# A change to a kernel

A Trainium2 kernel in raw Bass. Each change is traced through the code before it is run; then its result is given, and at the end why.

## The inputs

From the reference program:

~~~python
kernel_name = 'mk_flamingo_gated_d2_seqx_r8_72f58e'
~~~

The reference program's inputs, by name, type and shape:

~~~text
x: float32 [8, 128, 512]
ctx_4096: float32 [8, 128, 512]
mask_SxS2_bk0: bool [128, 128]
g_xattn: float32 [2]
g_ffn: float32 [2]
L0_ffn_lora_A: float32 [8, 16, 512]
L0_ffn_lora_B: float32 [8, 512, 16]
L0_ffn_W: float32 [512, 512]
L0_ffn_bias: float32 [512]
L0_ffn_lora_weights: float32 [8]
L1_xattn_w_q: float32 [512, 512]
L1_xattn_w_k: float32 [128, 512]
L1_xattn_w_v: float32 [128, 512]
L1_xattn_w_out: float32 [512, 512]
L1_ffn_A: float32 [64, 16, 512]
L1_ffn_B: float32 [64, 512, 16]
L1_ffn_Wr: float32 [64, 512]
~~~

## The kernel

This version passes the check below. Parts that the changes do not touch are left out, as marked.

~~~python
from contextlib import ExitStack
import numpy as np
import concourse.bass as bass
from concourse import mybir
F32 = mybir.dt.float32
BF16 = mybir.dt.bfloat16
F32R = mybir.dt.float32r
ALU = mybir.AluOpType
ACT = mybir.ActivationFunctionType
AX = mybir.AxisListType.X
B, S, D = 8, 128, 512
P = 128
C = D // P
PAIRS = B // 2
EPS = 1e-5
DELAYS = 9
TAKEN = -2.0 ** 127
# ... lines 18 to 23 stand in the diff
VW = DH + 1
SLOTS = (0, 1, 0), (0, 0, 1)
TOP_ROW = 3 * 32
STACK = TOP_ROW + 4
EXPERTS, TOPK, RANK = 64, 16, 16
KR = EXPERTS * RANK
KC = KR // P
def transform_matrices():
    t = np.arange(S)
    r = np.arange(S)
    re = r <= HALF
    k = np.where(re, r, r - HALF)
    a = 2 * np.pi * np.outer(k, t) / S
    cos, sin = np.cos(a), np.sin(a)
    sin[HALF] = 0.0
    fa = np.where(re[:, None], cos, -sin)
    w = np.where((k == 0) | (k == HALF), 1.0, 2.0)[:, None] / S
# ... lines 41 to 56 left out
MATS = list(transform_matrices())
def flamingo_kernel(nc, x, ctx_in, mask, mask_t, gates, w_base, lora_a, lora_b, lora_w, bias, wq, wk, wv, wo,
                    moe_a, moe_b, w_router, mats, parity, out):
    with ExitStack() as st:
        def sb(name, shape, dt=F32):
            return st.enter_context(nc.sbuf_tensor(name, shape, dt))
        def sem(name):
            return st.enter_context(nc.semaphore(name))
        def sems(name):
            return [sem(f"{name}{u}") for u in (0, 1)]
        X = sb("X", [P, B, D])
        stats = sb("stats", [P, B, 2])
        rstd = sb("rstd", [P, B])
        ident = sb("ident", [P, P])[:]
# ... lines 71 to 75 left out
        tg = sb("tg", [P, 4])
        WQ = sb("WQ", [P, 2, C, D], F32R)
        WK = sb("WK", [P, 2, C, P], F32R)
        WV = sb("WV", [P, 2, C, P], F32R)
        WO = sb("WO", [P, 2, C, D], F32R)
# ... lines 81 to 83 left out
        ctx_s = sb("ctx_s", [P, 2, D])
        xn = sb("xn", [P, 2, D])
# ... lines 86 to 90 left out
        def sb1(name, shape, dt=F32):
            return early.enter_context(nc.sbuf_tensor(name, shape, dt))
        M = sb1("M", [P, len(MATS), S])
        mat = {n: M[:, k, :] for k, n in enumerate(MATS)}
        W0 = sb1("W0", [P, C, D])
        W0p = sb1("W0p", [P, 2, C, D], F32R)
        xT2 = sb1("xT2", [P, 2, 2, C, P], F32R)
        xn2 = sb1("xn2", [P, 2, D])
        LA = sb1("LA", [P, D])
# ... lines 100 to 121 stand in the diff
        early.close()
        MA = sb("MA", [P, 2, C, KR], F32R)
        MB = sb("MB", [P, 2, KC, D], F32R)
        WR = sb("WR", [P, 2, C, EXPERTS], F32R)
        cT = sb("cT", [P, C, 2, 2, P], F32R)
# ... lines 127 to 129 left out
        qst = sb("qst", [P, 2, PAIRS_G, D], F32R)
# ... lines 131 to 133 left out
        att, aT = xn, xT
        ET = sb("ET", [P, 4, HPG, S])
# ... lines 136 to 142 left out
        rt = ctx_s[:, :, 5 * EXPERTS:5 * EXPERTS + 16].rearrange("p u (k e) -> p u k e", k=2)
        rs = ctx_s[:, :, 5 * EXPERTS + 16:5 * EXPERTS + 20]
        q_turn = nc.dram_tensor("q_turn", (P, 2, 2, HPG * S), F32, kind="Internal").ap()
        k_turn = nc.dram_tensor("k_turn", (P, 2, 2, 2 * S), F32, kind="Internal").ap()
        bank = st.enter_context(nc.psum_tensor("bank", [P, 8, D], F32))
        x_in, ctx_ld = [sem(f"x_in{b}") for b in range(B)], sems("ctx_ld")
        rest_in = sem("rest_in")
        mats_in, gate_in, mask_in = sem("mats_in"), sem("gate_in"), sem("mask_in")
        lora_in = sem("lora_in")
        attn_in, attn_high, x_spec_out = sem("attn_in"), sem("attn_high"), sem("x_spec_out")
        raw_in, raw_scaled, raw_high, raw_split = (sem(n) for n in ("raw_in", "raw_scaled", "raw_high", "raw_split"))
        consts_set, tanh_done, scaled = sem("consts_set"), sem("tanh_done"), sem("scaled")
        ready_bf = sem("ready_bf")
        bn_done = [sem(f"bn_done{p}") for p in range(4)]
        mv_done = [sem(f"mv_done{p}") for p in range(4)]
        stats_done = [sem(f"stats_done{p}") for p in range(4)]
        rstd_done = [sem(f"rstd_done{p}") for p in range(4)]
# ... lines 160 to 172 stand in the diff
        xT_high = [sem(f"xT_high{p}") for p in range(4)]
        xT_low = [sem(f"xT_low{p}") for p in range(4)]
        y_mm = sem("y_mm")
        cT_high, cT_low, q_mm, q_high, q_low, k_mm, v_mm, k_set, k_high, k_low, v_set = (
            sem(n) for n in ("cT_high", "cT_low", "q_mm", "q_high", "q_low", "k_mm", "v_mm", "k_set", "k_high", "k_low", "v_set"))
        ones_set = sem("ones_set")
        stacked, maxima_in = sems("stacked"), sems("maxima_in")
        q_away, k_away = sem("q_away"), sem("k_away")
        score_mm, row_max, mT_mm, mT_high, mT_low = (sem(n) for n in ("score_mm", "row_max", "mT_mm", "mT_high", "mT_low"))
        less_mm, probs, av_mm = (sem(n) for n in ("less_mm", "probs", "av_mm"))
        inv_den, att_set, aT_mm, aT_high, aT_low, o_mm = (
            sem(n) for n in ("inv_den", "att_set", "aT_mm", "aT_high", "aT_low", "o_mm"))
        r_mm, h_mm, r_top, r_less, r_top2, r_less2, r_neg, r_exp, r_kept, r_sum, r_inv, gate_set = (
            sem(n) for n in ("r_mm", "h_mm", "r_top", "r_less", "r_top2", "r_less2", "r_neg", "r_exp",
                             "r_kept", "r_sum", "r_inv", "gate_set"))
        hg_set, hT_mm, hT_high, hT_low, e_mm, stored = (
            sem(n) for n in ("hg_set", "hT_mm", "hT_high", "hT_low", "e_mm", "stored"))
        attn_weights = (wq, WQ), (wk, WK), (wv, WV), (wo, WO)
        N_ATTN = len(attn_weights)
        staged = [(w_router, WR, None, 1.0)]
# ... lines 193 to 199 stand in the diff
        MAX_BANKS = 8
        MAX_RING = *RING, *LESS_RING
        def max_bank(u, n):
            if u == 0 or n < MAX_FIRST:
# ... lines 204 to 214 left out
            return bank[:, (FIRST_BANK if first else AHEAD_BANK)[item, n], :]
        block = st.enter_context(nc.Block())
        @block.sync
        def _(sp):
# ... lines 219 to 253 stand in the diff
                    sp.dma_start(k_turn, kp[:].rearrange("p w u e n -> p w u (e n)").bitcast(F32)).then_inc(k_away, 16)
                if not after_group:
                    keys_away()
                sp.wait_ge(q_low, 2 * pair + 2)
                sp.dma_start(q_turn, qp[:].rearrange("p w u j n -> p w u (j n)").bitcast(F32)).then_inc(q_away, 16)
                if after_group:
                    keys_away()
                sp.wait_ge(q_away, 16 * pair + 16)
                for u in (0, 1):
                    if after_group:
                        after_group(u)
                    for slot, part in enumerate(SLOTS[0]):
                        sp.dma_start(qst[32 * slot:32 * slot + 32, u, :, :].bitcast(F32),
                                     q_turn.rearrange("(r p) w u n -> w u p r n", p=32)[part, u]).then_inc(stacked[u], 16)
                    if u == 0:
                        sp.wait_ge(k_away, 16 * pair + 16)
# ... lines 270 to 281 left out
            with sp.Fori(0, PAIRS - 1) as i:
                for u in (0, 1):
                    sp.wait_ge(cT_mm[u], i + 1)
                    sp.dma_start(ctx_s[:, u, :], ctx_in[2 * i + u + 2]).then_inc(ctx_ld[u], 16)
                maxima(i, 1)
                stack(i + 1, lambda u: sp.wait_ge(less_mm, STEPS * i + GROUPS * (u + 1)))
                maxima(i + 1, 0)
            maxima(PAIRS - 1, 1)
            with sp.Fori(0, PAIRS) as i:
                for u in (0, 1):
                    sp.wait_ge(x_new[3][u], i + 2)
                    sp.dma_start(out[2 * i + u], X[:, 2 * i + u, :]).then_inc(stored, 16)
            sp.wait_ge(stored, 16 * B)
        @block.gpsimd
        def _(pool):
            g = nc.gpsimd
            g.memset(zero_eps[:, 0:1], 0.0).then_inc(consts_set, 1)
# ... lines 299 to 321 stand in the diff
                src, parts, gate, factor = staged[n]
                w = raw[:, 0:src.shape[1] * src.shape[2]].rearrange("p (c n) -> p c n", c=src.shape[1])
                if n:
                    pool.wait_ge(raw_split, N_ATTN + n)
                pool.dma_start(w, src).then_inc(raw_in, 16)
                scales = sum(x[2] is not None for x in staged[:n])
                pool.wait_ge(raw_in, 16 * (n + 1))
                if gate is not None:
                    g.tensor_scalar(w, w, tg[:, gate:gate + 1], factor, ALU.mult, ALU.mult).then_inc(raw_scaled, 1)
                    pool.wait_ge(raw_scaled, scales + 1)
                g.tensor_copy(parts[:, 0], w).then_inc(raw_high, 1)
# ... lines 333 to 359 stand in the diff
            pool.wait_ge(x_new[0][1], PAIRS + 1)
# ... lines 361 to 367 stand in the diff
            for u in (0, 1):
                pool.wait_ge(x_new[1][u], PAIRS + 1)
            for n in range(len(staged)):
                split(n)
            with pool.Fori(0, PAIRS) as i:
                for u in (0, 1):
                    inverse_std(3, 2 * i + u, u)
        @block.scalar
        def _(act):
            a = nc.scalar
            act.dma_start(g_in[:], gates).then_inc(gate_in, 16)
            act.dma_start(ident, mats[:, MATS.index("ID"), :]).then_inc(rest_in, 16)
            act.wait_ge(gate_in, 16)
# ... lines 381 to 426 stand in the diff
                    act.wait_ge(xT_mm[2], 2 * pair + n + 1)
                    copy(xT3[:, :, 0, n, :], o.rearrange("p (c n) -> p c n", c=C)).then_inc(xT_high[2], 1)
                elif item == "c":
                    act.wait_ge(cT_mm[n], pair + 1)
                    copy(cT[:, :, 0, n, :], o.rearrange("p (c n) -> p c n", c=C)).then_inc(cT_high, 1)
                elif item == "q":
                    act.wait_ge(q_mm, 2 * pair + n + 1)
                    for u in (0, 1):
                        copy(qp[:, 0, u, 2 * n:2 * n + 2, :],
                             o.rearrange("p (j u n) -> p j u n", j=2, u=2)[:, :, u, :]).then_inc(q_high, 1)
                elif item == "k":
                    act.wait_ge(k_set, 2 * pair + 2)
                    copy(kp[:, 0, :, :, :], kf[:]).then_inc(k_high, 1)
            def turned_high(b, u):
                act.wait_ge(xT_mm[1], b + 1)
                copy(xT2[:, u, 0, :, :], bank[:, 6 + u, :]).then_inc(xT_high[1], 1)
# ... lines 443 to 502 left out
        def _(dve):
# ... lines 504 to 506 left out
            def token_stats(p, b, u):
                settle()
                v.bn_stats(bn[:, u, :], X[:, b, :]).then_inc(bn_done[p], 1)
# ... lines 510 to 513 left out
                v.tensor_tensor(stats[:, b, :], mv[:, u, :], zero_eps[:], ALU.add).then_inc(stats_done[p], 1)
            def low(dst, whole, high):
                return v.tensor_tensor(dst, whole, high.bitcast(F32), ALU.subtract)
            def normalise(p, b, u):
# ... lines 518 to 524 stand in the diff
                dve.wait_ge(bn_done[0], b + 1)
# ... lines 526 to 614 stand in the diff
            v.tensor_scalar(never[:], mask_u8[:], 0.0, TAKEN, ALU.is_equal, ALU.mult).then_inc(ready_bf, 1)
            def turned_low(b, u):
                dve.wait_ge(xT_high[1], b + 1)
                low(xT2[:, u, 1, :, :], bank[:, 6 + u, :], xT2[:, u, 0, :, :]).then_inc(xT_low[1], 1)
            def add_feed_forward(b, u, i):
                dve.wait_ge(x_bias, b + 1)
                dve.wait_ge(y_mm, b + 1)
                v.tensor_tensor(X[:, b, :], bank[:, 4 + u, :], x_plus_bias[u], ALU.add).then_inc(x_new[1][u], 1)
                dve.wait_ge(x_new[1][u], i + 2)
                token_stats(2, b, u)
            def ahead_low(pair, item, n):
# ... lines 626 to 632 left out
                elif item == "q":
                    dve.wait_ge(q_high, 4 * pair + 2 * n + 2)
                    js = slice(2 * n, 2 * n + 2)
                    for u in (0, 1):
                        last = low(qp[:, 1, u, js, :], o.rearrange("p (j u n) -> p j u n", j=2, u=2)[:, :, u, :],
# ... lines 638 to 803 left out
            experts_step(B - 2, 0, last_steps=True)
            turned_gated_low(B - 1, 1)
            add_experts(B - 1, 1)
        @block.tensor
        def _(pe):
            t = nc.tensor
            def mm(o, l, r, start=True, stop=True):
                return t.matmul(o, l, r, start=start, stop=stop)
            def mm3(o, l, r, start=True, stop=True):
                mm(o, l[0], r[0], start, False)
                mm(o, l[0], r[1], False, False)
                return mm(o, l[1], r[0], False, stop)
            def transposes(o, src):
                for c in range(C):
# ... lines 818 to 881 stand in the diff
            def feed_forward(b, u, i):
                pe.wait_ge(x_new[1][u], i + 1)
                pe.wait_ge(xT_low[1], b + 1)
                for c in range(C):
                    last = mm3(bank[:, 4 + u, :], [xT2[:, u, w, c, :] for w in (0, 1)],
                               [W0p[:, w, c, :] for w in (0, 1)], c == 0, c == C - 1)
                last.then_inc(y_mm, 1)
            turned(0, 0)
            pe.wait_ge(x_new[0][1], PAIRS + 1)
            pe.wait_ge(w0_low, C)
            def ahead_mm(pair, item, n, after_maxima=None):
                o = input_bank(pair, item, n)
                if item == "x":
                    pe.wait_ge(normed[2], 2 * pair + n + 1)
                    if after_maxima is not None:
# ... lines 897 to 905 left out
                elif item == "q":
# ... lines 907 to 909 left out
                    for j in (0, 1):
                        js = slice((2 * n + j) * P, (2 * n + j + 1) * P)
                        for c in range(C):
                            last = mm3(o[:, j * 2 * S:(j + 1) * 2 * S], [WQ[:, w, c, js] for w in (0, 1)],
                                       [xT3[:, c, w, :, :] for w in (0, 1)], c == 0, c == C - 1)
                    last.then_inc(q_mm, 1)
                elif item == "k":
                    pe.wait_ge(cT_low, 2 * pair + 2)
                    values_mm(o, 0)
                    for c in range(C):
                        last = mm3(o[:, 0:2 * S], [WK[:, w, c, :] for w in (0, 1)], [cT[:, c, w, :, :] for w in (0, 1)],
# ... lines 921 to 925 left out
            def values_mm(o, u):
                for c in range(C):
                    last = mm3(o[:, (2 + u) * S:(3 + u) * S], [cT[:, c, w, u, :] for w in (0, 1)],
# ... lines 929 to 944 left out
            def scores_for_max(i, u, banks):
                b = 2 * i + u
                for n in banks:
# ... lines 948 to 958 left out
                    for jl in (0, 1):
                        j = 2 * half + jl
                        last = mm(o[:, jl * 256:(jl + 1) * 256], qst[0:TOP_ROW, u, r, j * P:(j + 1) * P],
# ... lines 962 to 981 left out
            def attend(i, s):
# ... lines 983 to 986 left out
                for j in range(HPG):
                    at = (g % 4 * HPG + j) * VW
                    last = mm(bank[:, AV_BANK[g // 4], at:at + VW], ET[:, s % 4, j, :], vx[:, u, g, :])
# ... lines 990 to 997 left out
            def output_projection(i, u, chunks=range(C)):
                pe.wait_ge(aT_low, 2 * i + u + 1)
                for c in chunks:
                    last = mm3(bank[:, SPARE, :], [aT[:, u, w, c, :] for w in (0, 1)], [WO[:, w, c, :] for w in (0, 1)],
# ... lines 1002 to 1007 left out
            def router_mm(b, u):
                pe.wait_ge(xT_low[3], b + 1)
                for c in range(C):
                    last = mm3(bank[:, 4 * u + 1, 0:EXPERTS], [xT[:, u, w, c, :] for w in (0, 1)],
                               [WR[:, w, c, :] for w in (0, 1)], c == 0, c == C - 1)
                last.then_inc(r_mm, 1)
            def experts_in(b, u, i):
                pe.wait_ge(x_new[3][u], i + 1)
                for q in (0, 1):
                    for c in range(C):
                        last = mm3(bank[:, 4 * u + 2 + q, :], [xT[:, u, w, c, :] for w in (0, 1)],
# ... lines 1019 to 1066 left out
            def experts_out(b, u):
                for c in range(KC):
                    if c % C == 0:
                        pe.wait_ge(hT_low, 2 * b + c // C + 1)
                    last = mm3(bank[:, 4 * u + 2, :], [hT[u][:, w, c, :] for w in (0, 1)], [MB[:, w, c, :] for w in (0, 1)],
# ... lines 1072 to 1126 left out
~~~

## The check

Each version is built for the chip and then run in the instruction-level simulator with its race detector on. The run must end, and the outputs must be finite and agree with the reference within bounds. A version can fail by a data race, a semaphore race, a deadlock, NaN or inf, wrong values, a read of memory that it has not written, or a refusal by the build. The simulator fills memory that was never written with NaN and refuses most reads of bytes that still belong to an earlier tile.

## Change 1, to the kernel above

~~~diff
--- before.py
+++ after.py
@@ -18,6 +18,8 @@
 HALF = S // 2
 STAND_IN = -1.5 * 2.0 ** 127
 FILL = 7
+SETS = 3
+PICKS = 3 * C + 1
 HEADS, GROUPS, DH = 32, 8, 16
 HPG = HEADS // GROUPS
 PAIRS_G = GROUPS // 2
@@ -100,22 +102,20 @@
         LB = sb1("LB", [P, D])
         lw = sb1("lw", [P, 2])
         BI = sb1("BI", [P, D])
-        spectra = sb1("spectra", [P, 2, 4, D])
+        spectra = sb1("spectra", [P, SETS, 4, D])
         x_spec = sb1("x_spec", [P, 2, D])
         raw_attn = [sb1(f"raw_attn{n}", [P, C, w])[:] for n, w in enumerate((D, P, P))]
         raw_attn += [raw.rearrange("p (c n) -> p c n", c=C)]
-        products = sb1("products", [P, 2, 4, D])
-        B1s, B2s, C1s, C2s = ([spectra[:, u, k, :] for u in (0, 1)] for k in range(4))
-        spec = [[products[:, u, k, :] for k in range(4)] for u in (0, 1)]
+        corr_terms = sb1("corr_terms", [P, 2, 2, D])
+        delay_terms = sb1("delay_terms", [P, 4, D])
+        even_s = sb1("even_s", [P, D])
+        B1s, B2s, C1s, C2s = ([spectra[:, v, k, :] for v in range(SETS)] for k in range(4))
         x_plus_bias = [spectra[:, u, 0, :] for u in (0, 1)]
-        less = sb1("less", [P, 2, 2, C, S + FILL])
+        less = sb1("less", [P, 2, C, S + FILL])
         expc = sb1("expc", [P, 2, C, S])
-        kept = sb1("kept", [P, 2, C, S])
         wts = sb1("wts", [P, 2, C, S])
         wT = sb1("wT", [P, 2, D])
-        top9 = sb1("top9", [P, 2, C, DELAYS])
-        nxt = sb1("nxt", [P, 2, C, 8])
-        ninth = sb1("ninth", [P, 2, C, 8])
+        top16 = sb1("top16", [P, 2, C, 16])
         ntop = sb1("ntop", [P, 2, C])
         vals = sb1("vals", [P, 2, C, DELAYS])
         vsum = sb1("vsum", [P, 2, 2, C])
@@ -160,13 +160,14 @@
         normed = [sem(f"normed{p}") for p in range(4)]
         x_new = [sems(f"x_new{p}_") for p in range(4)]
         a_mm, cyc_mm, cT_mm = sem("a_mm"), sem("cyc_mm"), sems("cT_mm")
-        half_mm, cyc_twice, half_twice = sems("half_mm"), sems("cyc_twice"), sems("half_twice")
+        half_mm, cyc_twice, half_twice = sem("half_mm"), sems("cyc_twice"), sems("half_twice")
         cyc_out, half_out = sem("cyc_out"), sem("half_out")
-        corr_prod, corr_mm = sem("corr_prod"), sem("corr_mm")
-        top8, neg_top, less8, next8, ninth_set = (sem(n) for n in ("top8", "neg_top", "less8", "next8", "ninth_set"))
-        less9, kept_mask, vals_sub, vals_exp = (sem(n) for n in ("less9", "kept_mask", "vals_sub", "vals_exp"))
-        exp_c, vals_sum, inv_sum, w_built = (sem(n) for n in ("exp_c", "vals_sum", "inv_sum", "w_built"))
-        wt_mm, wt_out, we_mm, wo_mm, spec_prod, inv_mm = (sem(n) for n in ("wt_mm", "wt_out", "we_mm", "wo_mm", "spec_prod", "inv_mm"))
+        first_prod, corr_prod, corr_mm = sem("first_prod"), sem("corr_prod"), sem("corr_mm")
+        picked, neg_top, less8 = (sem(n) for n in ("picked", "neg_top", "less8"))
+        exp_kept, vals_sub, vals_exp = (sem(n) for n in ("exp_kept", "vals_sub", "vals_exp"))
+        exp_c, summed, w_built = (sem(n) for n in ("exp_c", "summed", "w_built"))
+        wt_mm, wt_out, we_mm, wo_mm, we_out, inv_mm = (sem(n) for n in ("wt_mm", "wt_out", "we_mm", "wo_mm", "we_out", "inv_mm"))
+        even_prod, odd_prod = sem("even_prod"), sem("odd_prod")
         lora_mm, lora_folded, w0_high, w0_low = (sem(n) for n in ("lora_mm", "lora_folded", "w0_high", "w0_low"))
         x_bias = sem("x_bias")
         xT_mm = [sem(f"xT_mm{p}") for p in range(4)]
@@ -193,7 +194,11 @@
         staged += [(moe_a[:, c:c + 2, :], MA[:, :, c:c + 2, :], None, 1.0) for c in range(0, C, 2)]
         staged += [(moe_b[:, c:c + 4, :], MB[:, :, c:c + 4, :], 3, 2.0) for c in range(0, KC, 4)]
         FIRST = {4: (("c", 0), ("c", 1), ("x", 0), ("x", 1)), 5: (("k", 0), ("q", 0), ("q", 1)), 6: (("v", 1),), 7: ()}
-        LORA_BANK = 3, 1, 2, 3
+        DELAYED_BANK, EVEN_BANK, ODD_BANK = 0, 1, 2
+        CORR_BANK = 4, 3
+        TURN_BANK, CYC_BANK, HALF_BANK = 5, 6, 7
+        LORA_BANK = CYC_BANK, HALF_BANK, CYC_BANK, HALF_BANK
+        LEAD = 3
         RING, INPUT_BANK, LESS_RING, AV_BANK, SPARE = (0, 1), 2, (3, 4), (5, 6), 7
         TURNED_MAX = INPUT_BANK, SPARE
         STEPS = 2 * GROUPS
@@ -219,35 +224,46 @@
             for u in (0, 1):
                 for p in range(4):
                     sp.sem_inc(x_new[p][u], 1)
+            def rows_in(b):
+                sp.dma_start(X[:, b, :], x[b]).then_inc(x_in[b], 16)
+            def context_in(b):
+                if b >= 2:
+                    sp.wait_ge(half_mm, b - 1)
+                sp.dma_start(ctx_s[:, b % 2, :], ctx_in[b % B]).then_inc(ctx_ld[b % 2], 16)
+            def both_halves(b):
+                v = b % SETS
+                sp.wait_ge(cyc_out, 2 * b + 2)
+                sp.dma_start(B1s[v][HALF + 1:S], B1s[v][1:HALF]).then_inc(cyc_twice[b % 2], 16)
+                sp.dma_start(B2s[v][1:HALF], B2s[v][HALF + 1:S]).then_inc(cyc_twice[b % 2], 16)
+                sp.dma_start(B2s[v][0:1], ctx_in[b, S - 1:S]).then_inc(cyc_twice[b % 2], 16)
+                sp.wait_ge(half_out, 2 * b + 2)
+                sp.dma_start(C1s[v][HALF:S], C1s[v][0:HALF]).then_inc(half_twice[b % 2], 16)
+                sp.dma_start(C2s[v][0:HALF], C2s[v][HALF:S]).then_inc(half_twice[b % 2], 16)
             sp.dma_start(M[:, 0:2, :], mats[:, 0:2, :]).then_inc(mats_in, 16)
-            for u in (0, 1):
-                sp.dma_start(ctx_s[:, u, :], ctx_in[u]).then_inc(ctx_ld[u], 16)
-                sp.dma_start(X[:, u, :], x[u]).then_inc(x_in[u], 16)
+            context_in(0)
+            rows_in(0)
+            rows_in(1)
+            context_in(1)
             sp.dma_start(M[:, 2:, :], mats[:, 2:, :]).then_inc(rest_in, 16)
-            def both_halves(b, u):
-                sp.wait_ge(cyc_out, 2 * b + 2)
-                sp.dma_start(B1s[u][HALF + 1:S], B1s[u][1:HALF]).then_inc(cyc_twice[u], 16)
-                sp.dma_start(B2s[u][1:HALF], B2s[u][HALF + 1:S]).then_inc(cyc_twice[u], 16)
-                sp.dma_start(B2s[u][0:1], ctx_in[b, S - 1:S]).then_inc(cyc_twice[u], 16)
-                sp.wait_ge(half_out, 2 * b + 2)
-                sp.dma_start(C1s[u][HALF:S], C1s[u][0:HALF]).then_inc(half_twice[u], 16)
-                sp.dma_start(C2s[u][0:HALF], C2s[u][HALF:S]).then_inc(half_twice[u], 16)
-            both_halves(0, 0)
-            sp.dma_start(X[:, 2, :], x[2]).then_inc(x_in[2], 16)
-            both_halves(1, 1)
-            for b in range(3, B):
-                sp.dma_start(X[:, b, :], x[b]).then_inc(x_in[b], 16)
+            rows_in(2)
+            both_halves(0)
+            context_in(2)
+            rows_in(3)
+            both_halves(1)
+            context_in(3)
+            rows_in(4)
+            rows_in(5)
+            both_halves(2)
+            context_in(4)
+            rows_in(6)
+            rows_in(7)
             for tile, src in (W0, w_base), (LA, lora_a), (LB, lora_b), (lw[:, 0:1], lora_w), (BI, bias):
                 sp.dma_start(tile[:], src).then_inc(lora_in, 16)
             for tile, src in (mask_u8[:, 0, :], mask), (mask_u8[:, 1, :], mask_t), (par[:], parity):
                 sp.dma_start(tile, src).then_inc(mask_in, 16)
-            with sp.Fori(0, PAIRS - 1) as i:
-                for u in (0, 1):
-                    sp.dma_start(ctx_s[:, u, :], ctx_in[2 * i + u + 2]).then_inc(ctx_ld[u], 16)
-                for u in (0, 1):
-                    both_halves(2 * i + u + 2, u)
-            for u in (0, 1):
-                sp.dma_start(ctx_s[:, u, :], ctx_in[u]).then_inc(ctx_ld[u], 16)
+            for b in range(LEAD, B):
+                both_halves(b)
+                context_in(b + 2)
             def stack(pair, after_group):
                 def keys_away():
                     sp.wait_ge(k_low, pair + 1)
@@ -299,23 +315,40 @@
             g.memset(zero_eps[:, 1:2], EPS).then_inc(consts_set, 1)
             g.memset(neg_half[:], -0.5).then_inc(consts_set, 1)
             g.memset(less[:], STAND_IN).then_inc(consts_set, 1)
-            g.memset(ninth[:], STAND_IN).then_inc(consts_set, 1)
-            pool.wait_ge(consts_set, 5)
+            pool.wait_ge(consts_set, 4)
             def inverse_std(p, b, u):
                 pool.wait_ge(stats_done[p], b + 1)
-                pool.wait_ge(consts_set, 5)
+                pool.wait_ge(consts_set, 4)
                 g.tensor_tensor(rstd[:, bass.ds(b, 1)], stats[:, b, 1:2], neg_half[:], ALU.pow).then_inc(rstd_done[p], 1)
-            def correlation_products(b, u, i):
-                pool.wait_ge(x_spec_out, b + 1)
-                pool.wait_ge(cyc_twice[u], 48 * i + 48)
-                for n, Bs in enumerate((B1s[u], B2s[u])):
-                    g.tensor_tensor(spec[u][n], x_spec[:, u, :], Bs, ALU.mult).then_inc(corr_prod, 1)
+            def normalise_early(b):
+                inverse_std(0, b, b % 2)
+                pool.wait_ge(rstd_done[0], b + 1)
+                pool.wait_ge(a_mm, b - 1)
+                g.tensor_scalar(xn[:, b % 2, :], X[:, b, :], stats[:, b, 0:1], rstd[:, b:b + 1],
+                                ALU.subtract, ALU.mult).then_inc(normed[0], 1)
+            def correlation_products(b):
+                pool.wait_ge(x_spec_out, b - 1)
+                pool.wait_ge(cyc_twice[b % 2], 48 * (b // 2) + 48)
+                pool.wait_ge(corr_mm, b - 1)
+                for n, Bs in enumerate((B1s, B2s)):
+                    g.tensor_tensor(corr_terms[:, b % 2, n, :], x_spec[:, b % 2, :], Bs[b % SETS], ALU.mult).then_inc(corr_prod, 1)
+            def even_products(b):
+                pool.wait_ge(we_out, b + 1)
+                if b:
+                    pool.wait_ge(inv_mm, b)
+                for n, Bs in enumerate((B1s, B2s)):
+                    g.tensor_tensor(delay_terms[:, n, :], even_s[:], Bs[b % SETS], ALU.mult).then_inc(even_prod, 1)
+            def attention_split(n):
+                parts = attn_weights[n][1]
+                pool.wait_ge(attn_high, n + 1)
+                g.tensor_tensor(parts[:, 1], raw_attn[n], parts[:, 0].bitcast(F32), ALU.subtract).then_inc(raw_split, 1)
+            def base_low(c):
+                pool.wait_ge(w0_high, c + 1)
+                g.tensor_tensor(W0p[:, 1, c, :], W0[:, c, :], W0p[:, 0, c, :].bitcast(F32), ALU.subtract).then_inc(w0_low, 1)
             for b in (0, 1):
                 inverse_std(0, b, b)
-            correlation_products(0, 0, 0)
-            correlation_products(1, 1, 0)
-            for b in range(2, B):
-                inverse_std(0, b, b % 2)
+            for b in (2, 3):
+                normalise_early(b)
             for n, (src, _) in enumerate(attn_weights):
                 pool.dma_start(raw_attn[n], src).then_inc(attn_in, 16)
             def split(n):
@@ -333,27 +366,29 @@
                 pool.wait_ge(raw_high, n + 1)
                 g.tensor_tensor(parts[:, 1], w, parts[:, 0].bitcast(F32), ALU.subtract).then_inc(raw_split, 1)
             pool.wait_ge(tanh_done, 1)
-            pool.wait_ge(lora_in, 16 * 5)
-            g.tensor_scalar(lw[:, 1:2], lw[:, 0:1], tg[:, 1:2], 2.0, ALU.mult, ALU.mult).then_inc(scaled, 1)
-            pool.wait_ge(scaled, 1)
-            g.tensor_scalar(LB[:], LB[:], lw[:, 1:2], 1.0, ALU.mult, ALU.mult).then_inc(scaled, 1)
-            g.tensor_scalar(W0[:], W0[:], tg[:, 1:2], 1.0, ALU.mult, ALU.mult).then_inc(scaled, 1)
-            g.tensor_scalar(BI[:], BI[:], tg[:, 1:2], 1.0, ALU.mult, ALU.mult).then_inc(scaled, 1)
-            with pool.Fori(0, PAIRS - 1) as i:
-                for u in (0, 1):
-                    b = 2 * i + u
-                    pool.wait_ge(inv_mm, b + 1)
-                    correlation_products(b + 2, u, i + 1)
-                    inverse_std(1, b, u)
-            pool.wait_ge(attn_in, 16 * N_ATTN)
-            g.tensor_scalar(raw_attn[3], raw_attn[3], tg[:, 2:3], 1.0, ALU.mult, ALU.mult).then_inc(scaled, 1)
-            for n, (_, parts) in enumerate(attn_weights):
-                pool.wait_ge(attn_high, n + 1)
-                g.tensor_tensor(parts[:, 1], raw_attn[n], parts[:, 0].bitcast(F32), ALU.subtract).then_inc(raw_split, 1)
-            inverse_std(1, B - 2, 0)
-            for c in range(C):
-                pool.wait_ge(w0_high, c + 1)
-                g.tensor_tensor(W0p[:, 1, c, :], W0[:, c, :], W0p[:, 0, c, :].bitcast(F32), ALU.subtract).then_inc(w0_low, 1)
+            for b in range(B):
+                if b + 2 < B:
+                    correlation_products(b + 2)
+                if b:
+                    inverse_std(1, b - 1, (b - 1) % 2)
+                even_products(b)
+                if b + 4 < B:
+                    normalise_early(b + 4)
+                if b == 4:
+                    pool.wait_ge(lora_in, 16 * 5)
+                    g.tensor_scalar(lw[:, 1:2], lw[:, 0:1], tg[:, 1:2], 2.0, ALU.mult, ALU.mult).then_inc(scaled, 1)
+                    pool.wait_ge(scaled, 1)
+                    g.tensor_scalar(LB[:], LB[:], lw[:, 1:2], 1.0, ALU.mult, ALU.mult).then_inc(scaled, 1)
+                    g.tensor_scalar(W0[:], W0[:], tg[:, 1:2], 1.0, ALU.mult, ALU.mult).then_inc(scaled, 1)
+                    g.tensor_scalar(BI[:], BI[:], tg[:, 1:2], 1.0, ALU.mult, ALU.mult).then_inc(scaled, 1)
+                if b == 5:
+                    pool.wait_ge(attn_in, 16 * N_ATTN)
+                    g.tensor_scalar(raw_attn[3], raw_attn[3], tg[:, 2:3], 1.0, ALU.mult, ALU.mult).then_inc(scaled, 1)
+                if b == 6:
+                    for c in range(C):
+                        base_low(c)
+            for n in range(N_ATTN):
+                attention_split(n)
             inverse_std(1, B - 1, 1)
             pool.wait_ge(scaled, 4)
             pool.wait_ge(x_new[0][0], PAIRS + 1)
@@ -361,7 +396,7 @@
             with pool.Fori(0, PAIRS) as i:
                 for u in (0, 1):
                     pool.wait_ge(x_new[1][u], i + 1)
-                    pool.wait_ge(consts_set, 5)
+                    pool.wait_ge(consts_set, 4)
                     g.tensor_tensor(x_plus_bias[u], X[:, 2 * i + u, :], BI[:], ALU.add).then_inc(x_bias, 1)
                 for u in (0, 1):
                     inverse_std(2, 2 * i + u, u)
@@ -381,46 +416,73 @@
             a.activation(tg[:], g_in[:], ACT.Tanh).then_inc(tanh_done, 1)
             def copy(dst, src):
                 return a.activation(dst, src, ACT.Copy)
-            def spectra_out(b, u, i):
-                k = 4 * u
+            def context_spectra(b):
+                v = b % SETS
                 act.wait_ge(cyc_mm, b + 1)
-                copy(B1s[u][0:HALF + 1], bank[0:HALF + 1, k + 3, :]).then_inc(cyc_out, 1)
-                copy(B2s[u][HALF:S], bank[HALF:S, k + 3, :]).then_inc(cyc_out, 1)
-                act.wait_ge(half_mm[u], i + 1)
-                copy(C1s[u][0:HALF], bank[0:HALF, k + 1, :]).then_inc(half_out, 1)
-                copy(C2s[u][HALF:S], bank[HALF:S, k + 1, :]).then_inc(half_out, 1)
+                if b >= SETS:
+                    act.wait_ge(even_prod, 2 * (b - SETS) + 2)
+                copy(B1s[v][0:HALF + 1], bank[0:HALF + 1, CYC_BANK, :]).then_inc(cyc_out, 1)
+                copy(B2s[v][HALF:S], bank[HALF:S, CYC_BANK, :]).then_inc(cyc_out, 1)
+                act.wait_ge(half_mm, b + 1)
+                if b >= SETS:
+                    act.wait_ge(odd_prod, 2 * (b - SETS) + 2)
+                copy(C1s[v][0:HALF], bank[0:HALF, HALF_BANK, :]).then_inc(half_out, 1)
+                copy(C2s[v][HALF:S], bank[HALF:S, HALF_BANK, :]).then_inc(half_out, 1)
+            def rows_spectrum(b):
                 act.wait_ge(a_mm, b + 1)
-                copy(x_spec[:, u, :], bank[:, k + 2, :]).then_inc(x_spec_out, 1)
-            def weights(b, u):
-                k = 4 * u
+                if b >= 4:
+                    act.wait_ge(corr_prod, 2 * (b - 3))
+                copy(x_spec[:, b % 2, :], bank[:, TURN_BANK, :]).then_inc(x_spec_out, 1)
+            def exponentials(b):
+                u = b % 2
                 act.wait_ge(neg_top, b + 1)
                 act.wait_ge(less8, C * b + C)
+                if b >= 2:
+                    act.wait_ge(exp_kept, b - 1)
                 for c in range(C):
-                    a.activation(expc[:, u, c, :], bank[:, k + 0, c * S:(c + 1) * S], ACT.Exp,
+                    a.activation(expc[:, u, c, :], bank[:, CORR_BANK[u], c * S:(c + 1) * S], ACT.Exp,
                                  bias=ntop[:, u, c:c + 1]).then_inc(exp_c, 1)
+            def top_exponentials(b):
                 act.wait_ge(vals_sub, b + 1)
-                a.activation(vals[:, u, :, :], vals[:, u, :, :], ACT.Exp).then_inc(vals_exp, 1)
-            def weights_turned(b, u):
+                a.activation(vals[:, b % 2, :, :], vals[:, b % 2, :, :], ACT.Exp).then_inc(vals_exp, 1)
+            def weights_turned(b):
                 act.wait_ge(wt_mm, b + 1)
-                copy(wT[:, u, :], bank[:, 4 * u + 2, :]).then_inc(wt_out, 1)
-            for u in (0, 1):
-                spectra_out(u, u, 0)
-            weights(0, 0)
-            with act.Fori(0, PAIRS - 1) as i:
-                for u in (0, 1):
-                    b = 2 * i + u
-                    weights_turned(b, u)
-                    spectra_out(b + 2, u, i + 1)
-                    weights(b + 1, 1 - u)
-            weights_turned(B - 2, 0)
-            act.wait_ge(scaled, 5)
-            for n, (_, parts) in enumerate(attn_weights):
-                copy(parts[:, 0], raw_attn[n]).then_inc(attn_high, 1)
-            weights(B - 1, 1)
-            weights_turned(B - 1, 1)
-            for c in range(C):
-                act.wait_ge(lora_folded, c + 1)
-                copy(W0p[:, 0, c, :], W0[:, c, :]).then_inc(w0_high, 1)
+                if b >= 2:
+                    act.wait_ge(wo_mm, b - 1)
+                copy(wT[:, b % 2, :], bank[:, TURN_BANK, :]).then_inc(wt_out, 1)
+            def even_spectrum(b):
+                act.wait_ge(we_mm, b + 1)
+                if b:
+                    act.wait_ge(even_prod, 2 * b)
+                copy(even_s[:], bank[:, EVEN_BANK, :]).then_inc(we_out, 1)
+            context_spectra(0)
+            context_spectra(1)
+            context_spectra(2)
+            exponentials(0)
+            rows_spectrum(2)
+            top_exponentials(0)
+            for b in range(B):
+                weights_turned(b)
+                even_spectrum(b)
+                if b + 1 < B:
+                    exponentials(b + 1)
+                if b + LEAD < B:
+                    context_spectra(b + LEAD)
+                if b + 1 < B:
+                    top_exponentials(b + 1)
+                if b + LEAD < B:
+                    rows_spectrum(b + LEAD)
+                if b == 5:
+                    act.wait_ge(scaled, 5)
+                    for c in (0, 1):
+                        act.wait_ge(lora_folded, c + 1)
+                        copy(W0p[:, 0, c, :], W0[:, c, :]).then_inc(w0_high, 1)
+                if b == 6:
+                    for c in (2, 3):
+                        act.wait_ge(lora_folded, c + 1)
+                        copy(W0p[:, 0, c, :], W0[:, c, :]).then_inc(w0_high, 1)
+                    for n, (_, parts) in enumerate(attn_weights):
+                        copy(parts[:, 0], raw_attn[n]).then_inc(attn_high, 1)
             def ahead_high(pair, item, n):
                 o = input_bank(pair, item, n)
                 if item == "x":
@@ -518,7 +580,7 @@
                 dve.wait_ge(rstd_done[p], b + 1)
                 v.tensor_scalar((xn2 if p == 1 else xn)[:, u, :], X[:, b, :], stats[:, b, 0:1], rstd[:, bass.ds(b, 1)],
                                 ALU.subtract, ALU.mult).then_inc(normed[p], 1)
-            dve.wait_ge(consts_set, 5)
+            dve.wait_ge(consts_set, 4)
             def first_stats(b):
                 dve.wait_ge(x_in[b], 16)
                 v.bn_stats(bn[:, b % 2, :], X[:, b, :]).then_inc(bn_done[0], 1)
@@ -526,89 +588,98 @@
                 v.bn_aggr(mv[:, b % 2, :], bn[:, b % 2, :]).then_inc(mv_done[0], 1)
                 dve.wait_ge(mv_done[0], b + 1)
                 v.tensor_tensor(stats[:, b, :], mv[:, b % 2, :], zero_eps[:], ALU.add).then_inc(stats_done[0], 1)
-            def pick_nine(b, u):
-                corr = bank[:, 4 * u, :].rearrange("p (c s) -> p c s", c=C)
+            def first_products(b):
+                dve.wait_ge(a_mm, b + 1)
+                dve.wait_ge(cyc_twice[b], 48)
+                for n, Bs in enumerate((B1s, B2s)):
+                    v.tensor_tensor(corr_terms[:, b, n, :], bank[:, TURN_BANK, :], Bs[b], ALU.mult).then_inc(first_prod, 1)
+            def pick_eight(b):
+                u = b % 2
+                corr = bank[:, CORR_BANK[u], :].rearrange("p (c s) -> p c s", c=C)
                 dve.wait_ge(corr_mm, b + 1)
                 settle()
                 for c in range(C):
-                    v.max(top9[:, u, c, 0:8], corr[:, c, :]).then_inc(top8, 1)
-                dve.wait_ge(top8, C * b + C)
-                v.tensor_scalar(ntop[:, u, :], top9[:, u, :, 0], -1.0, None, ALU.mult).then_inc(neg_top, 1)
+                    v.max(top16[:, u, c, 0:8], corr[:, c, :]).then_inc(picked, 1)
+                dve.wait_ge(picked, PICKS * b + C)
+                v.tensor_scalar(ntop[:, u, :], top16[:, u, :, 0], -1.0, None, ALU.mult).then_inc(neg_top, 1)
                 for c in range(C):
-                    v.match_replace(less[:, u, 0, c, 0:S], top9[:, u, c, 0:8], corr[:, c, :], TAKEN).then_inc(less8, 1)
+                    v.match_replace(less[:, 0, c, 0:S], top16[:, u, c, 0:8], corr[:, c, :], TAKEN).then_inc(less8, 1)
+            def pick_ninth(b):
+                u = b % 2
                 dve.wait_ge(less8, C * b + C)
                 settle()
                 for c in range(C):
-                    v.max(nxt[:, u, c, :], less[:, u, 0, c, 0:S]).then_inc(next8, 1)
-                dve.wait_ge(next8, C * b + C)
-                v.tensor_copy(ninth[:, u, :, 0], nxt[:, u, :, 0]).then_inc(ninth_set, 1)
-                v.tensor_copy(top9[:, u, :, 8], nxt[:, u, :, 0]).then_inc(ninth_set, 1)
-                dve.wait_ge(ninth_set, 2 * b + 2)
-                v.tensor_tensor(vals[:, u, :, :], top9[:, u, :, :],
+                    v.max(top16[:, u, c, 8:16], less[:, 0, c, 0:S]).then_inc(picked, 1)
+                dve.wait_ge(picked, PICKS * b + 2 * C)
+                v.tensor_tensor(vals[:, u, :, :], top16[:, u, :, 0:DELAYS],
                                 ntop[:, u, :].unsqueeze(2).broadcast_to([P, C, DELAYS]), ALU.add).then_inc(vals_sub, 1)
-            def delay_weights(b, u):
-                dve.wait_ge(vals_sub, b + 1)
+                v.memset(top16[:, u, :, DELAYS:16], STAND_IN).then_inc(picked, 1)
+                dve.wait_ge(picked, PICKS * b + 2 * C + 1)
                 settle()
                 for c in range(C):
-                    v.match_replace(less[:, u, 1, c, :], ninth[:, u, c, :], less[:, u, 0, c, :], TAKEN).then_inc(less9, 1)
-                dve.wait_ge(less9, C * b + C)
-                v.tensor_scalar(kept[:, u, :, :], less[:, u, 1, :, 0:S], TAKEN, None, ALU.is_equal).then_inc(kept_mask, 1)
+                    v.match_replace(less[:, 1, c, :], top16[:, u, c, 8:16], less[:, 0, c, :], TAKEN).then_inc(picked, 1)
                 dve.wait_ge(vals_exp, b + 1)
-                v.reduce_sum(vsum[:, u, 0, :], vals[:, u, :, :], AX).then_inc(vals_sum, 1)
-                dve.wait_ge(vals_sum, b + 1)
-                v.reciprocal(vsum[:, u, 1, :], vsum[:, u, 0, :]).then_inc(inv_sum, 1)
-                dve.wait_ge(inv_sum, b + 1)
-                dve.wait_ge(kept_mask, b + 1)
+                v.reduce_sum(vsum[:, u, 0, :], vals[:, u, :, :], AX).then_inc(summed, 1)
+                dve.wait_ge(picked, PICKS * b + PICKS)
                 dve.wait_ge(exp_c, C * b + C)
-                for c in range(C):
-                    v.scalar_tensor_tensor(wts[:, u, c, :], expc[:, u, c, :], vsum[:, u, 1, c:c + 1],
-                                           kept[:, u, c, :], ALU.mult, ALU.mult).then_inc(w_built, 1)
-            def delay_products(b, u, i):
-                k = 4 * u
-                dve.wait_ge(we_mm, b + 1)
-                v.tensor_tensor(spec[u][0], bank[:, k + 3, :], B1s[u], ALU.mult).then_inc(spec_prod, 1)
-                v.tensor_tensor(spec[u][1], bank[:, k + 3, :], B2s[u], ALU.mult).then_inc(spec_prod, 1)
+                v.scalar_tensor_tensor(expc[:, u, :, :], less[:, 1, :, 0:S], TAKEN, expc[:, u, :, :],
+                                       ALU.is_equal, ALU.mult).then_inc(exp_kept, 1)
+                dve.wait_ge(summed, 2 * b + 1)
+                v.reciprocal(vsum[:, u, 1, :], vsum[:, u, 0, :]).then_inc(summed, 1)
+                dve.wait_ge(summed, 2 * b + 2)
+                dve.wait_ge(exp_kept, b + 1)
+                if b >= 2:
+                    dve.wait_ge(wt_mm, b - 1)
+                v.tensor_tensor(wts[:, u, :, :], expc[:, u, :, :],
+                                vsum[:, u, 1, :].unsqueeze(2).broadcast_to([P, C, S]), ALU.mult).then_inc(w_built, 1)
+            def odd_products(b):
                 dve.wait_ge(wo_mm, b + 1)
-                dve.wait_ge(half_twice[u], 32 * i + 32)
-                v.tensor_tensor(spec[u][2], bank[:, k + 1, :], C1s[u], ALU.mult).then_inc(spec_prod, 1)
-                v.tensor_tensor(spec[u][3], bank[:, k + 1, :], C2s[u], ALU.mult).then_inc(spec_prod, 1)
-            def add_delayed(b, u, i):
+                dve.wait_ge(half_twice[b % 2], 32 * (b // 2) + 32)
+                if b:
+                    dve.wait_ge(inv_mm, b)
+                for n, Cs in enumerate((C1s, C2s)):
+                    v.tensor_tensor(delay_terms[:, 2 + n, :], bank[:, ODD_BANK, :], Cs[b % SETS], ALU.mult).then_inc(odd_prod, 1)
+            def add_delayed(b):
+                u = b % 2
                 dve.wait_ge(inv_mm, b + 1)
-                v.scalar_tensor_tensor(X[:, b, :], bank[:, 4 * u, :], tg[:, 0:1], X[:, b, :],
+                v.scalar_tensor_tensor(X[:, b, :], bank[:, DELAYED_BANK, :], tg[:, 0:1], X[:, b, :],
                                        ALU.mult, ALU.add).then_inc(x_new[0][u], 1)
-                dve.wait_ge(x_new[0][u], i + 2)
+                dve.wait_ge(x_new[0][u], b // 2 + 2)
                 token_stats(1, b, u)
-            def correlate_step(b, u, i, last_steps=False):
-                if not last_steps:
-                    normalise(0, b + 2, u)
-                delay_products(b, u, i)
-                pick_nine(b + 1, 1 - u)
-                delay_weights(b + 1, 1 - u)
-                add_delayed(b, u, i)
-            for b in (0, 1):
-                first_stats(b)
-            for u in (0, 1):
-                normalise(0, u, u)
-            pick_nine(0, 0)
-            first_stats(2)
-            delay_weights(0, 0)
-            for b in range(3, B):
-                first_stats(b)
-            with dve.Fori(0, PAIRS - 1) as i:
-                for u in (0, 1):
-                    correlate_step(2 * i + u, u, i)
-            correlate_step(B - 2, 0, PAIRS - 1, last_steps=True)
             def fold(c):
                 dve.wait_ge(scaled, 3)
                 dve.wait_ge(lora_mm, c + 1)
                 v.tensor_tensor(W0[:, c, :], bank[:, LORA_BANK[c], :], W0[:, c, :], ALU.add).then_inc(lora_folded, 1)
-            for c in range(C - 1):
-                fold(c)
-            for u in (0, 1):
-                normalise(1, u, u)
-            delay_products(B - 1, 1, PAIRS - 1)
-            fold(C - 1)
-            add_delayed(B - 1, 1, PAIRS - 1)
+            for b in (0, 1):
+                first_stats(b)
+                normalise(0, b, b)
+            first_stats(2)
+            first_products(0)
+            first_stats(3)
+            first_products(1)
+            first_stats(4)
+            pick_eight(0)
+            pick_ninth(0)
+            for b in range(B):
+                if b:
+                    add_delayed(b - 1)
+                if b + 5 < B:
+                    first_stats(b + 5)
+                if b + 1 < B:
+                    pick_eight(b + 1)
+                if b == 7:
+                    for u in (0, 1):
+                        normalise(1, u, u)
+                odd_products(b)
+                if b + 1 < B:
+                    pick_ninth(b + 1)
+                if b == 5:
+                    fold(0)
+                    fold(1)
+                if b == 6:
+                    fold(2)
+                    fold(3)
+            add_delayed(B - 1)
             dve.wait_ge(rest_in, 32)
             v.tensor_copy(ident_bf[:], ident).then_inc(ready_bf, 1)
             dve.wait_ge(mask_in, 48)
@@ -818,64 +889,90 @@
                     last = t.transpose(o[:, c * P:(c + 1) * P], src[:, c * P:(c + 1) * P], ident)
                 return last
             pe.wait_ge(mats_in, 16)
-            def spectra(b, u, i, read=None):
-                k, c_in = 4 * u, ctx_s[:, u, :]
-                pe.wait_ge(ctx_ld[u], 16 * i + 16)
-                if read is not None:
-                    pe.wait_ge(spec_prod, read)
-                mm(bank[:, k + 3, :], mat["FA"], c_in).then_inc(cyc_mm, 1)
-                mm(bank[:, k + 1, :], mat["FL"], c_in).then_inc(half_mm[u], 1)
+            def context_spectra(b):
+                c_in = ctx_s[:, b % 2, :]
+                pe.wait_ge(ctx_ld[b % 2], 16 * (b // 2) + 16)
+                if b:
+                    pe.wait_ge(cyc_out, 2 * b)
+                mm(bank[:, CYC_BANK, :], mat["FA"], c_in).then_inc(cyc_mm, 1)
+                if b:
+                    pe.wait_ge(half_out, 2 * b)
+                mm(bank[:, HALF_BANK, :], mat["FL"], c_in).then_inc(half_mm, 1)
+            def rows_spectrum(b):
                 pe.wait_ge(normed[0], b + 1)
-                mm(bank[:, k + 2, :], mat["FA"], xn[:, u, :]).then_inc(a_mm, 1)
-            def correlate(b, u, i):
-                pe.wait_ge(x_new[0][u], i + 1)
-                pe.wait_ge(corr_prod, 2 * b + 2)
+                if b in (1, 2):
+                    pe.wait_ge(first_prod, 2 * b)
+                if b >= LEAD:
+                    pe.wait_ge(wt_out, b - 2)
+                mm(bank[:, TURN_BANK, :], mat["FA"], xn[:, b % 2, :]).then_inc(a_mm, 1)
+            def correlate(b):
+                u = b % 2
+                if b < 2:
+                    pe.wait_ge(first_prod, 2 * b + 2)
+                else:
+                    pe.wait_ge(corr_prod, 2 * b - 2)
+                    pe.wait_ge(exp_c, C * (b - 1))
                 for c in range(C):
                     cs = slice(c * P, (c + 1) * P)
-                    mm(bank[:, 4 * u, cs], spec[u][0][:, cs], mat["G1"], stop=False)
-                    last = mm(bank[:, 4 * u, cs], spec[u][1][:, cs], mat["G2"], start=False)
+                    mm(bank[:, CORR_BANK[u], cs], corr_terms[:, u, 0, cs], mat["G1"], stop=False)
+                    last = mm(bank[:, CORR_BANK[u], cs], corr_terms[:, u, 1, cs], mat["G2"], start=False)
                 last.then_inc(corr_mm, 1)
-            def weight_spectra(b, u):
-                k = 4 * u
-                pe.wait_ge(w_built, C * b + C)
-                pe.wait_ge(x_spec_out, b + 1)
+            def weights_turned(b):
+                pe.wait_ge(w_built, b + 1)
+                if b + 2 < B:
+                    pe.wait_ge(x_spec_out, b + 1)
                 for c in range(C):
-                    last = t.transpose(bank[:, k + 2, c * P:(c + 1) * P], wts[:, u, c, :], ident)
+                    last = t.transpose(bank[:, TURN_BANK, c * P:(c + 1) * P], wts[:, b % 2, c, :], ident)
                 last.then_inc(wt_mm, 1)
-                pe.wait_ge(cyc_out, 2 * b + 2)
-                pe.wait_ge(half_out, 2 * b + 2)
+            def weight_spectra(b):
                 pe.wait_ge(wt_out, b + 1)
-                mm(bank[:, k + 3, :], mat["FA"], wT[:, u, :]).then_inc(we_mm, 1)
-                mm(bank[:, k + 1, :], mat["FO"], wT[:, u, :]).then_inc(wo_mm, 1)
-            def delayed_sum(b, u):
-                for n, name in enumerate(("H1", "H2", "J1", "J2")):
-                    pe.wait_ge(spec_prod, 4 * b + n + 1)
-                    last = mm(bank[:, 4 * u, :], mat[name], spec[u][n], start=n == 0, stop=n == 3)
+                if b:
+                    pe.wait_ge(we_out, b)
+                mm(bank[:, EVEN_BANK, :], mat["FA"], wT[:, b % 2, :]).then_inc(we_mm, 1)
+                if b:
+                    pe.wait_ge(odd_prod, 2 * b)
+                mm(bank[:, ODD_BANK, :], mat["FO"], wT[:, b % 2, :]).then_inc(wo_mm, 1)
+            def delayed_sum(b):
+                if b:
+                    pe.wait_ge(x_new[0][(b - 1) % 2], (b - 1) // 2 + 2)
+                pe.wait_ge(odd_prod, 2 * b + 2)
+                mm(bank[:, DELAYED_BANK, :], mat["J1"], delay_terms[:, 2, :], True, False)
+                mm(bank[:, DELAYED_BANK, :], mat["J2"], delay_terms[:, 3, :], False, False)
+                for n, name in enumerate(("H1", "H2")):
+                    pe.wait_ge(even_prod, 2 * b + n + 1)
+                    last = mm(bank[:, DELAYED_BANK, :], mat[name], delay_terms[:, n, :], False, n == 1)
                 last.then_inc(inv_mm, 1)
-            def correlate_step(b, u, i, last_steps=False):
-                weight_spectra(b, u)
-                correlate(b + 1, 1 - u, i + u)
-                if not last_steps:
-                    spectra(b + 2, u, i + 1, read=4 * b + 4)
-                delayed_sum(b, u)
-            for u in (0, 1):
-                spectra(u, u, 0)
+            def low_rank(c):
+                if c >= 2:
+                    pe.wait_ge(lora_folded, c - 1)
+                mm(bank[:, LORA_BANK[c], :], LA[:, c * P:(c + 1) * P], LB[:]).then_inc(lora_mm, 1)
+            context_spectra(0)
+            rows_spectrum(0)
+            context_spectra(1)
+            rows_spectrum(1)
             pe.wait_ge(rest_in, 32)
-            correlate(0, 0, 0)
-            with pe.Fori(0, PAIRS - 1) as i:
-                for u in (0, 1):
-                    correlate_step(2 * i + u, u, i)
-            correlate_step(B - 2, 0, PAIRS - 1, last_steps=True)
-            pe.wait_ge(lora_in, 16 * 5)
-            pe.wait_ge(scaled, 3)
-            def low_rank(c):
-                mm(bank[:, LORA_BANK[c], :], LA[:, c * P:(c + 1) * P], LB[:]).then_inc(lora_mm, 1)
-            for c in range(C - 1):
-                low_rank(c)
-            weight_spectra(B - 1, 1)
-            pe.wait_ge(lora_folded, 1)
-            low_rank(C - 1)
-            delayed_sum(B - 1, 1)
+            correlate(0)
+            context_spectra(2)
+            rows_spectrum(2)
+            for b in range(B):
+                weights_turned(b)
+                if b + 1 < B:
+                    correlate(b + 1)
+                weight_spectra(b)
+                if b + LEAD < B:
+                    context_spectra(b + LEAD)
+                    rows_spectrum(b + LEAD)
+                if b == 5:
+                    pe.wait_ge(lora_in, 16 * 5)
+                    pe.wait_ge(scaled, 3)
+                    pe.wait_ge(half_out, 2 * B)
+                    low_rank(0)
+                    low_rank(1)
+                if b == 6:
+                    low_rank(2)
+                    low_rank(3)
+                delayed_sum(b)
+            pe.wait_ge(lora_folded, C)
             def turned(b, u):
                 pe.wait_ge(normed[1], b + 1)
                 transposes(bank[:, 6 + u, :], xn2[:, u, :]).then_inc(xT_mm[1], 1)
~~~

### Trace

1. The diff, in order.
- Constants: SETS=3, PICKS=3*C+1=13.
- Buffers: `spectra` goes to 3 slots. `products` becomes `corr_terms`, `delay_terms` and `even_s`. `less` loses its u axis. `kept`, `nxt` and `ninth` go, and `top9` becomes `top16`.
- Semaphores: `half_mm` is now one; `half_twice` and `cyc_twice` stay two each. New ones are `first_prod`, `picked`, `exp_kept`, `summed`, `we_out`, `even_prod` and `odd_prod`.
- Banks: delayed 0, even 1, odd 2, corr 4/3, turn 5, cyc 6, half 7; LoRA uses 6, 7, 6, 7.
- SP: loads reordered, `both_halves(b)` with v=b%3.
- Pool: `normalise_early`, `correlation_products`, `even_products`, static loop.
- ACT, DVE and PE: loops split into smaller functions with new waits.

2. Space in bytes per partition: spectra +8192, products −16384, corr_terms +8192, delay_terms +8192, even_s +2048, less −4320, kept −4096, pick tiles 800→512. The net is +1536, and the total cannot be formed from the printed lines.

3. Pick counts. Per b, `picked` gets C=4, then 4, then 1 (memset), then 4: 13=PICKS. The waits 13b+4, 13b+8, 13b+9 and 13b+13 match. Does the memset supply what `ninth` held? It fills `top16[..., 9:16]` with STAND_IN, leaving the ninth at index 8. The fill columns of `less[:, 0]` hold seven STAND_INs from the pool memset, so the seven extra matches fall there. In `exp_kept`, `is_equal` TAKEN then mult gives the masked exponentials.

4. Is `expc[:, u]` overwritten while `w_built(b-2)` reads it? ACT waits only `exp_kept >= b-1`, which is raised before that read. But it also waits `less8` for b, which follows `corr_mm`. `correlate(b)` on PE follows `weights_turned(b-1)` with `w_built >= b`. Ordered by that chain.

5. Banks. Corr: `correlate(b)` waits `exp_c >= C*(b-1)`, exactly exponentials(b-2); for b=2 that is 4. Turn bank 5: rows 1 and 2 wait `first_prod` 2 and 4. Transpose 0 waits `x_spec_out >= 1` (rows 2), and rows 3 waits `wt_out >= 1`. Cyc and half banks wait `cyc_out`/`half_out >= 2b`. Bank 0 waits x_new of b-1. LoRA waits `half_out >= 16`, then `lora_folded` 1 and 2. All bank reuses shown have a wait.

6. Products. `corr_prod` at b=2 is 2 and the wait is 2b-2=2; at b=7 it is 12. `x_spec` reuse at b=4 waits `corr_prod >= 2`. `delay_terms` waits `inv_mm >= b` on both writers. `even_s` reuse waits `even_prod >= 2b`. These counts agree.

7. Context loads. `context_in(b)` waits `half_mm >= b-1`, so ctx slot b%2 has been read by both matmuls of b-2. After these loads each `ctx_ld` stands at 80, as before.

8. Deadlock, first trip. SP both_halves(0) needs cyc_out 2 and half_out 2 from ACT, fed by PE context_spectra(0). DVE first_products(0) needs cyc_twice[0]=48. PE row 1 needs first_prod 2. Pool normalise_early(2) needs a_mm 1, and stats_done 3 comes before first_products(0) in DVE order. `pick_ninth(0)` needs vals_exp 1. ACT reaches it after rows_spectrum(2), which needs first_prod 4 and normed 3. All arrive. Trip 5: ACT waits scaled 5 (pool at b==5, needing we_out 6, already given by ACT) and lora_folded 2. DVE reaches the folds after pick_ninth(6), needing vals_exp 7, given earlier in ACT's trip 5. No cycle shows.

9. Can the two `cyc_twice` semaphores serve three sets? Increments for b and b+2 share one. SP issues both_halves(b+2) after `cyc_out >= 2b+6`. At b=0 that is ACT context_spectra(2), after PE context_spectra(2), which is after `correlate(0)` and its `first_prod >= 2`. That in turn follows `dve.wait_ge(cyc_twice[b], 48)`. For b=1, ACT context_spectra(3) follows exponentials(1), hence correlate(1) and `first_prod`, hence the DVE wait on cyc_twice; for b from 2 on, ACT context_spectra(b+2) follows exponentials(b), hence correlate(b) and `corr_prod`, hence the pool wait on cyc_twice. The 48s cannot mix.

10. Same question for `half_twice`. Its only waiter is `odd_products(b)`: `dve.wait_ge(half_twice[b % 2], 32 * (b // 2) + 32)`. At b=0 the wait is ≥32 on half_twice[0]. both_halves(0) adds 16+16 and both_halves(2) adds another 16+16. What holds back the latter? SP waits `half_out >= 6`, from ACT context_spectra(2) in its prologue. That waits `half_mm >= 3` and, since b<SETS, no `odd_prod`. PE context_spectra(2) waits `half_out >= 4` and `cyc_out >= 4`, plus correlate(0), whose chain covers cyc_twice only. Neither SP nor any engine in the chain has seen half_twice[0] reach 32. DVE odd_products(0) comes after pick_ninth(0) and pick_eight(1), long after SP may issue both_halves(2).

11. A middle trip: both_halves(5) against odd_products(3). ACT context_spectra(5) waits `odd_prod >= 2*(5-3)+2 = 6`, which covers odd_products up to 2 and so half_twice[0] for 2, but not half_twice[1] for 3. It therefore recurs up to b=5. The old code ordered this: PE `spectra` for b+2 waited `spec_prod` 4b+4, behind the half_twice wait of b.

12. Does issue order on the SP queue close it? The Trainium skill's DMA page says completion is not FIFO per issuing engine, and that two DMAs in flight sharing one semaphore let a count be filled by the later one. So the 32 can be met by parts of DMAs from b=0 and b=2, and `C1s[0][HALF:S]` can be read before it lands. On an ordinary schedule the early DMAs have long landed, so values would probably be right; the missing ordering is what the detector would see.

13. `normed[0]` now has DVE and Pool as incrementers. The Pool one for b=2 follows stats_done 3, issued by DVE after normalise(1) on a strict FIFO, so it cannot stand in for DVE's second.

14. Ranking: no deadlock, value or legality fault was found. The shared `half_twice[b % 2]` with a three-deep set is unordered for b=0 to 5 and is present on every schedule. Read before landing is its possible consequence, but the ambiguous wait itself comes first. The forecast is a semaphore race at `half_twice`.

Verdict before the run: it fails with a semaphore race (chance of passing: 14 in 100).

### Result

The version passed the check. It also gave the right result on a Trainium2 chip.

## Why change 1 passed

A near version was refused by the build:

~~~text
AssertionError: ran out of SBUF while allocating tensor ntop (dt.float32[128, 2, 4]); need 32B, have 0B (base=229344, top=229344)
  line 1221, in kernel: flamingo_kernel(nc, *args, out)
  line 118, in flamingo_kernel: ntop = sb1("ntop", [P, 2, C])
  line 93, in sb1: return early.enter_context(nc.sbuf_tensor(name, shape, dt))
~~~

From that version to this one (the hunks that bear on the fault; 5 others are left out):

~~~diff
--- before.py
+++ after.py
@@ -111,5 +112,5 @@
         B1s, B2s, C1s, C2s = ([spectra[:, v, k, :] for v in range(SETS)] for k in range(4))
         x_plus_bias = [spectra[:, u, 0, :] for u in (0, 1)]
-        less = sb1("less", [P, 2, 2, C, S + FILL])
+        less = sb1("less", [P, 2, C, S + FILL])
         expc = sb1("expc", [P, 2, C, S])
         wts = sb1("wts", [P, 2, C, S])
@@ -600,9 +600,9 @@
                 settle()
                 for c in range(C):
-                    v.max(top16[:, u, c, 0:8], corr[:, c, :]).then_inc(top8, 1)
-                dve.wait_ge(top8, C * b + C)
+                    v.max(top16[:, u, c, 0:8], corr[:, c, :]).then_inc(picked, 1)
+                dve.wait_ge(picked, PICKS * b + C)
                 v.tensor_scalar(ntop[:, u, :], top16[:, u, :, 0], -1.0, None, ALU.mult).then_inc(neg_top, 1)
                 for c in range(C):
-                    v.match_replace(less[:, u, 0, c, 0:S], top16[:, u, c, 0:8], corr[:, c, :], TAKEN).then_inc(less8, 1)
+                    v.match_replace(less[:, 0, c, 0:S], top16[:, u, c, 0:8], corr[:, c, :], TAKEN).then_inc(less8, 1)
             def pick_ninth(b):
                 u = b % 2
@@ -610,22 +610,22 @@
                 settle()
                 for c in range(C):
-                    v.max(top16[:, u, c, 8:16], less[:, u, 0, c, 0:S]).then_inc(next8, 1)
-                dve.wait_ge(next8, C * b + C)
+                    v.max(top16[:, u, c, 8:16], less[:, 0, c, 0:S]).then_inc(picked, 1)
+                dve.wait_ge(picked, PICKS * b + 2 * C)
                 v.tensor_tensor(vals[:, u, :, :], top16[:, u, :, 0:DELAYS],
                                 ntop[:, u, :].unsqueeze(2).broadcast_to([P, C, DELAYS]), ALU.add).then_inc(vals_sub, 1)
-                v.memset(top16[:, u, :, DELAYS:16], STAND_IN).then_inc(ninth_set, 1)
-                dve.wait_ge(ninth_set, b + 1)
+                v.memset(top16[:, u, :, DELAYS:16], STAND_IN).then_inc(picked, 1)
+                dve.wait_ge(picked, PICKS * b + 2 * C + 1)
                 settle()
                 for c in range(C):
-                    v.match_replace(less[:, u, 1, c, :], top16[:, u, c, 8:16], less[:, u, 0, c, :], TAKEN).then_inc(less9, 1)
+                    v.match_replace(less[:, 1, c, :], top16[:, u, c, 8:16], less[:, 0, c, :], TAKEN).then_inc(picked, 1)
                 dve.wait_ge(vals_exp, b + 1)
-                v.reduce_sum(vsum[:, u, 0, :], vals[:, u, :, :], AX).then_inc(vals_sum, 1)
-                dve.wait_ge(less9, C * b + C)
+                v.reduce_sum(vsum[:, u, 0, :], vals[:, u, :, :], AX).then_inc(summed, 1)
+                dve.wait_ge(picked, PICKS * b + PICKS)
                 dve.wait_ge(exp_c, C * b + C)
-                v.scalar_tensor_tensor(expc[:, u, :, :], less[:, u, 1, :, 0:S], TAKEN, expc[:, u, :, :],
+                v.scalar_tensor_tensor(expc[:, u, :, :], less[:, 1, :, 0:S], TAKEN, expc[:, u, :, :],
                                        ALU.is_equal, ALU.mult).then_inc(exp_kept, 1)
-                dve.wait_ge(vals_sum, b + 1)
-                v.reciprocal(vsum[:, u, 1, :], vsum[:, u, 0, :]).then_inc(inv_sum, 1)
-                dve.wait_ge(inv_sum, b + 1)
+                dve.wait_ge(summed, 2 * b + 1)
+                v.reciprocal(vsum[:, u, 1, :], vsum[:, u, 0, :]).then_inc(summed, 1)
+                dve.wait_ge(summed, 2 * b + 2)
                 dve.wait_ge(exp_kept, b + 1)
                 if b >= 2:
~~~

The near version's message is a full SBUF: `ntop` needs 32B and has 0B at top 229344. The line that differs before that allocation is `less = sb1("less", [P, 2, C, S + FILL])`. It takes 4320 bytes per partition where the near version took 8640, and the pass shows that the rest then fits.

The saving makes every batch share one `less`, the easiest place to break. DVE program order puts `pick_eight(b + 1)` after `pick_ninth(b)`, which has waited `picked` to `PICKS * b + PICKS`, so all reads of `less[:, 0]` are over. `dve.wait_ge(exp_kept, b + 1)` ends the read of `less[:, 1]` before its next write. Only columns `0:S` of `less[:, 0]` are rewritten, so the STAND_IN fill survives.

The shared `half_twice` also holds. `context_in(b + 2)` is issued after `both_halves(b)`, and PE waits its `ctx_ld` before the work that leads to `both_halves(b + 2)`. By the skill's DMA page, a semaphore increment lands after every earlier write of that SDMA engine. A 128-partition load uses 16 engines, so its full count likely covers the 64-partition copies. That the race detector orders them likewise is likely; no message says so.

The trace in hindsight. Step 10 went wrong: "Neither SP nor any engine in the chain has seen half_twice[0] reach 32." It quoted no `ctx_ld` wait. `pe.wait_ge(ctx_ld[b % 2], 16 * (b // 2) + 16)` stands in the very `context_spectra(2)` it discussed, and SP prints `both_halves(0)` before `context_in(2)`.

Step 12 then applied the page's "not FIFO" sentence without its condition: the example is a later k = 1 DMA after a k = 16 one. Here the later load spans 128 partitions and is waited in full before the next copies are issued. Steps 11 and 14 inherit the error; "present on every schedule" was never shown, and the passing version has no such reported fault.

Step 2's net of +1536 recounts correctly, but with no total it could not show how tight the space was. No step tested the dropped u axis of `less` for reuse: step 3 checked only counts and fill. The DVE call order and `exp_kept` wait would have closed it.

To carry over. When a semaphore is shared by two DMA batches, look for a full-count wait on a 16-engine DMA issued between them on that queue before calling the wait ambiguous. When a buffer loses its double-buffer axis, check each reuse against engine order and the waits on its last reader.
